# Second group norm's scale and bias moved into the centring pass, residual add handed to GpSimd, and the surrounding schedule shifted by one pair

A Trainium2 kernel in raw Bass, reviewed for correctness before it was run.

## The reference

~~~python
import numpy as np
import jax
import jax.numpy as jnp
def _softmax(x, axis=-1):
    return jax.nn.softmax(x, axis=axis)
def _gelu(x):
    return jax.nn.gelu(x, approximate=True)
def _silu(x):
    return jax.nn.silu(x)
def _sigmoid(x):
    return jax.nn.sigmoid(x)
def _layernorm(x, axis=-1, eps=1e-05):
    m = jnp.mean(x, axis=axis, keepdims=True)
    v = jnp.var(x, axis=axis, keepdims=True)
    return (x - m) / jnp.sqrt(v + eps)
def _scatter_add(tgt, idx, src, axis=0):
    return tgt.at[idx].add(src)
def _segment_sum(src, seg, n):
    return jax.ops.segment_sum(src, seg, n)
kernel_name = 'mk_conv_preact_d1_conv_nchw256_r4_664ca6'
def setup_inputs(seed: int=0):
    np.random.seed(seed)
    _w = jnp.asarray
    def _rec_inputs():
        import jax
        import jax.numpy as jnp
        _gk = jax.random.key(seed)
        x = -0.0003929 + 0.9999 * jax.random.normal(jax.random.fold_in(_gk, 1), (16, 64, 16, 16), jnp.float32)
        return x
    x = _rec_inputs()
    def _L0_conv_setup():
        import jax, jax.numpy as jnp
        import numpy as np
        HEADS = 8
        DIM_HEAD = 16
        DIM = 64
        HIDDEN = HEADS * DIM_HEAD
        EPS = 1e-05
        def group_norm(x, w, b, groups, eps=EPS):
            B, C, H, W = x.shape
            xg = x.reshape(B, groups, C // groups, H, W)
            mu = xg.mean(axis=(2, 3, 4), keepdims=True)
            var = xg.var(axis=(2, 3, 4), keepdims=True)
            xg = (xg - mu) * jax.lax.rsqrt(var + eps)
            x = xg.reshape(B, C, H, W)
            return x * w[None, :, None, None] + b[None, :, None, None]
        key = jax.random.key(seed)
        ks = jax.random.split(key, 4)
        B, H, W = (16, 16, 16)
        x = jax.random.normal(ks[0], (B, DIM, H, W), dtype=jnp.float32)
        qkv_w = jax.random.normal(ks[1], (3 * HIDDEN, DIM), dtype=jnp.float32) * 0.02
        qkv_b = jnp.zeros((3 * HIDDEN,), dtype=jnp.float32)
        out_w = jax.random.normal(ks[2], (DIM, HIDDEN), dtype=jnp.float32) * 0.02
        out_b = jnp.zeros((DIM,), dtype=jnp.float32)
        gn1_w = jnp.ones((DIM,), dtype=jnp.float32)
        gn1_b = jnp.zeros((DIM,), dtype=jnp.float32)
        gn2_w = jnp.ones((DIM,), dtype=jnp.float32)
        gn2_b = jnp.zeros((DIM,), dtype=jnp.float32)
        return {'x': x, 'gn1_w': gn1_w, 'gn1_b': gn1_b, 'qkv_w': qkv_w, 'qkv_b': qkv_b, 'out_w': out_w, 'out_b': out_b, 'gn2_w': gn2_w, 'gn2_b': gn2_b}
    _L0_conv_all = _L0_conv_setup()
    _L0_conv_in = {k: v for k, v in _L0_conv_all.items() if k in ('gn1_w', 'gn1_b', 'qkv_w', 'qkv_b', 'out_w', 'out_b', 'gn2_w', 'gn2_b')}
    del _L0_conv_all
    return {'x': x, 'L0_conv_gn1_w': _L0_conv_in['gn1_w'], 'L0_conv_gn1_b': _L0_conv_in['gn1_b'], 'L0_conv_qkv_w': _L0_conv_in['qkv_w'], 'L0_conv_qkv_b': _L0_conv_in['qkv_b'], 'L0_conv_out_w': _L0_conv_in['out_w'], 'L0_conv_out_b': _L0_conv_in['out_b'], 'L0_conv_gn2_w': _L0_conv_in['gn2_w'], 'L0_conv_gn2_b': _L0_conv_in['gn2_b']}
def reference(x, L0_conv_gn1_w, L0_conv_gn1_b, L0_conv_qkv_w, L0_conv_qkv_b, L0_conv_out_w, L0_conv_out_b, L0_conv_gn2_w, L0_conv_gn2_b):
    import jax
    import jax.numpy as jnp
    def _L0_conv_ref(x, gn1_w, gn1_b, qkv_w, qkv_b, out_w, out_b, gn2_w, gn2_b):
        import jax, jax.numpy as jnp
        import numpy as np
        HEADS = 8
        DIM_HEAD = 16
        DIM = 64
        HIDDEN = HEADS * DIM_HEAD
        EPS = 1e-05
        def group_norm(x, w, b, groups, eps=EPS):
            B, C, H, W = x.shape
            xg = x.reshape(B, groups, C // groups, H, W)
            mu = xg.mean(axis=(2, 3, 4), keepdims=True)
            var = xg.var(axis=(2, 3, 4), keepdims=True)
            xg = (xg - mu) * jax.lax.rsqrt(var + eps)
            x = xg.reshape(B, C, H, W)
            return x * w[None, :, None, None] + b[None, :, None, None]
        B, C, H, W = x.shape
        n = H * W
        scale = DIM_HEAD ** (-0.5)
        res = x
        xn = group_norm(x, gn1_w, gn1_b, 32)
        qkv = jnp.einsum('oc,bchw->bohw', qkv_w, xn) + qkv_b[None, :, None, None]
        q, k, v = jnp.split(qkv, 3, axis=1)
        q = q.reshape(B, HEADS, DIM_HEAD, n) * scale
        k = k.reshape(B, HEADS, DIM_HEAD, n)
        v = v.reshape(B, HEADS, DIM_HEAD, n)
        q_norm = jax.nn.softmax(q, axis=-1)
        k_norm = jax.nn.softmax(k, axis=-2)
        context = jnp.einsum('bhdn,bhen->bhde', k_norm, v)
        out = jnp.einsum('bhde,bhdn->bhen', context, q_norm)
        out = out.reshape(B, HIDDEN, H, W)
        out = jnp.einsum('oc,bchw->bohw', out_w, out) + out_b[None, :, None, None]
        out = group_norm(out, gn2_w, gn2_b, 1)
        return out + res
    def _gn(v, G=32, eps=1e-05):
        B_, C_, H_, W_ = v.shape
        g = v.reshape(B_, G, C_ // G, H_, W_)
        m = jnp.mean(g, axis=(2, 3, 4), keepdims=True)
        s = jnp.var(g, axis=(2, 3, 4), keepdims=True)
        return ((g - m) / jnp.sqrt(s + eps)).reshape(v.shape)
    def _ln_c(v, eps=1e-06):
        m = jnp.mean(v, axis=1, keepdims=True)
        s = jnp.var(v, axis=1, keepdims=True)
        return (v - m) / jnp.sqrt(s + eps)
    def _ln_t(v, eps=1e-05):
        m = jnp.mean(v, axis=-1, keepdims=True)
        s = jnp.var(v, axis=-1, keepdims=True)
        return (v - m) / jnp.sqrt(s + eps)
    def _to_tokens(v):
        B_, C_, H_, W_ = v.shape
        return v.reshape(B_, C_, H_ * W_).transpose(0, 2, 1)
    def _from_tokens(t, like):
        B_, C_, H_, W_ = like.shape
        return t.transpose(0, 2, 1).reshape(B_, C_, H_, W_)
    x = x + _L0_conv_ref(_gn(x), L0_conv_gn1_w, L0_conv_gn1_b, L0_conv_qkv_w, L0_conv_qkv_b, L0_conv_out_w, L0_conv_out_b, L0_conv_gn2_w, L0_conv_gn2_b)
    return x
_drawn_inputs = setup_inputs
def setup_inputs(seed=0):
    import zlib
    import numpy as np
    out = dict(_drawn_inputs(seed))
    spreads = {'L0_conv_gn1_w': (1.0, 0.6),
     'L0_conv_gn1_b': (0.0, 0.507),
     'L0_conv_qkv_b': (0.0, 0.1),
     'L0_conv_out_b': (0.0, 0.1),
     'L0_conv_gn2_w': (1.0, 0.2),
     'L0_conv_gn2_b': (0.0, 0.1)}
    factors = {'L0_conv_qkv_w': 3.233}
    for name, (base, spread) in spreads.items():
        noise = np.random.default_rng([zlib.crc32(name.encode()), seed]).standard_normal(out[name].shape)
        drawn = base * np.exp(spread * noise) if base else spread * noise
        out[name] = jnp.asarray(drawn.astype(out[name].dtype))
    for name, factor in factors.items():
        out[name] = (out[name] * factor).astype(out[name].dtype)
    return out
~~~

## The kernel before

This version passed the check below.

~~~python
import numpy as np
import concourse.bass as bass
import concourse.mybir as mybir
from contextlib import ExitStack
F32 = mybir.dt.float32
F32R = mybir.dt.float32r
ALU = mybir.AluOpType
ACT = mybir.ActivationFunctionType
AX = mybir.AxisListType
IMAGES, CHANNELS, SIDE = 16, 64, 16
PIX = SIDE * SIDE
HEADS, DIM = 8, 16
HIDDEN = HEADS * DIM
PAIRS = IMAGES // 2
P = 2 * CHANNELS
CHUNKS = PIX // 128
BLOCKS = 2 * CHUNKS
GROUPS = 32
GROUP_CH = CHANNELS // GROUPS
EPS = 1e-5
QSCALE = DIM ** -0.5
GROUPED = ((0, 1), (1, 4), (4, 8))
LAST = len(GROUPED) - 1
DMA = 16
GN1_W, GN1_B, OUT_B, GN2_W, GN2_B, LOW_ROW, PARAMS = range(7)
TILE = 64
TILES = HIDDEN // TILE
CENTER, AVG_IMAGE, MATRICES = slice(0, P), slice(P, 2 * P), 2 * P + TILE
HEAD_MASK = slice(2 * P, 2 * P + TILE)
Q, KV = slice(0, HIDDEN), slice(HIDDEN, 3 * HIDDEN)
FOLDS = CHANNELS + 1
IMAGE_SIZE = CHANNELS * PIX
EARLY = 2
WARM = (7, 4, 7, 4)
def attention_kernel(nc, x, params, weights, b_qkv, matrices, out):
    ctx = ExitStack()
    with ctx:
        def sb(name, shape, dt=F32):
            return ctx.enter_context(nc.sbuf_tensor(name, shape, dt))
        def sem(name):
            return ctx.enter_context(nc.semaphore(name))
        def bank(name, shape):
            return ctx.enter_context(nc.psum_tensor(name, shape, F32))
        x_sb = sb("x_sb", [P, PAIRS, PIX])
        par_avg = sb("par_avg", [P, PARAMS + P])
        par, avg_group = par_avg[:, 0:PARAMS], par_avg[:, PARAMS:PARAMS + P]
        mats = sb("mats", [P, MATRICES])
        w_all = sb("w_all", [P, 3 * HIDDEN + FOLDS])
        w_f, wo_sb = w_all[:, 0:3 * HIDDEN], w_all[:, 3 * HIDDEN:]
        brow = sb("brow", [P, 3 * HIDDEN])
        bhigh = sb("bhigh", [P, 3 * HIDDEN], F32R)
        bsplit = sb("bsplit", [P, 3 * HIDDEN], F32R)
        ones = sb("ones", [P, 128], F32R)
        scales = sb("scales", [P, PIX], F32R)
        xstat = sb("xstat", [P, PAIRS, 6])
        xmv = sb("xmv", [P, PAIRS, 2])
        dev = sb("dev", [P, PAIRS])
        dev2 = sb("dev2", [P, PAIRS])
        gvar = sb("gvar", [P, PAIRS])
        minus_mean_x = sb("minus_mean_x", [P, PAIRS])
        scaled_mean = sb("scaled_mean", [P, PAIRS])
        pow_in = sb("pow_in", [P, 2, PAIRS])
        rstd = sb("rstd", [P, 2, PAIRS])
        minus_half = sb("minus_half", [P, PAIRS])
        coef_a = sb("coef_a", [P, PAIRS])
        mean_a = sb("mean_a", [P, PAIRS])
        coef_b = sb("coef_b", [P, PAIRS])
        coef_p = sb("coef_p", [P, PAIRS])
        mean_r = sb("mean_r", [P, PAIRS])
        rest0 = sb("rest0", [P, PAIRS])
        xn = sb("xn", [P, 2, PIX])
        kmx = sb("kmx", [128, BLOCKS * HEADS])
        ek = sb("ek", [128, 2, BLOCKS * HIDDEN])
        tree = sb("tree", [128, BLOCKS * HEADS, 8])
        tree2 = sb("tree2", [128, BLOCKS * HEADS, 4])
        tree3 = sb("tree3", [128, BLOCKS * HEADS, 2])
        ks = sb("ks", [128, 2, BLOCKS * HEADS])
        rks = sb("rks", [128, BLOCKS * HEADS])
        vs = sb("vs", [128, 2, BLOCKS * HIDDEN])
        nqmax = sb("nqmax", [HIDDEN, 2, 2])
        eq = sb("eq", [HIDDEN, 2, 2, PIX])
        qs = sb("qs", [HIDDEN, 2, 2])
        rq = sb("rq", [HIDDEN, 2, 2])
        ctxm = sb("ctxm", [HIDDEN, 2, TILE])
        fold = sb("fold", [HIDDEN, 2, 2, FOLDS])
        obc = sb("obc", [P, 1])
        nb = sb("nb", [P, 2])
        oc = sb("oc", [P, 2, PIX])
        osq = sb("osq", [P, PIX])
        ssq = sb("ssq", [P, 2])
        ve = sb("ve", [P, 2])
        orstd = sb("orstd", [P, 2])
        coef_o = sb("coef_o", [P, 2])
        skip = sb("skip", [P, PAIRS, PIX])
        res = sb("res", [P, PAIRS, PIX])
        kv_ps = [bank(f"kv_ps{u}", [128, 2, CHUNKS, 2, HEADS, DIM]) for u in range(2)]
        q_ps = bank("q_ps", [128, 2, 2, PIX])
        o_ps = [bank(f"o_ps{u}", [128, 512]) for u in range(2)]
        MEAN, VAR = PIX + 2 * TILE, PIX + 2 * TILE + 1
        AVG, OBC = 512 - 2 * PAIRS, 512 - 2 * PAIRS - 1
        gavg_banks = (o_ps[0], o_ps[1], o_ps[1])
        x_in = [sem(f"x_in{n}") for n in range(len(GROUPED))]
        par_in, mats_in, w_in, b_in = (sem(n) for n in ("par_in", "mats_in", "w_in", "b_in"))
        half_ready, b_zero, ones_ready, scales_ready = sem("half_ready"), sem("b_zero"), sem("ones_ready"), sem("scales_ready")
        w_ready, bhigh_ready, b_ready = sem("w_ready"), sem("bhigh_ready"), sem("b_ready")
        wsum_step, wsum_ready = sem("wsum_step"), sem("wsum_ready")
        obc_ready = sem("obc_ready")
        xstat_ready, xmv_ready, gavg_done = sem("xstat_ready"), sem("xmv_ready"), sem("gavg_done")
        dev_ready, dev2_ready, gvar_ready = sem("dev_ready"), sem("dev2_ready"), sem("gvar_ready")
        mean_x_ready, scaled_ready = sem("mean_x_ready"), sem("scaled_ready")
        pow_ready, rstd_ready, mean_a_ready = sem("pow_ready"), sem("rstd_ready"), sem("mean_a_ready")
        pow0_ready, rstd0_ready, mean_r_ready = sem("pow0_ready"), sem("rstd0_ready"), sem("mean_r_ready")
        coef_ready, rest_ready = sem("coef_ready"), sem("rest_ready")
        xn_ready = [sem(f"xn_ready{u}") for u in range(2)]
        kv_done = [sem(f"kv_done{n}") for n in range(2)]
        q_done = [sem(f"q_done{n}") for n in range(2)]
        kmax_ready, ksub_ready, kexp_ready = sem("kmax_ready"), sem("ksub_ready"), sem("kexp_ready")
        tree_step = sem("tree_step")
        ksum_ready, rks_ready, vs_ready = sem("ksum_ready"), sem("rks_ready"), sem("vs_ready")
        qmax_ready, qexp_ready, rq_ready = sem("qmax_ready"), sem("qexp_ready"), sem("rq_ready")
        ctx_done, ctxm_ready, fold_done, fold_ready = (
            sem("ctx_done"), sem("ctxm_ready"), sem("fold_done"), sem("fold_ready"))
        out_done, nb_ready = sem("out_done"), sem("nb_ready")
        ssq_ready, oc_ready, var_done = sem("ssq_ready"), sem("oc_ready"), sem("var_done")
        ve_ready, gn2_ready, coef_o_ready = sem("ve_ready"), sem("gn2_ready"), sem("coef_o_ready")
        skip_ready, res_ready = sem("skip_ready"), sem("res_ready")
        stored = sem("stored")
        def rows(image):
            return slice(image * CHANNELS, (image + 1) * CHANNELS)
        def folded(image):
            return slice(image * FOLDS, (image + 1) * FOLDS)
        def context_of(r):
            return o_ps[r][:, PIX:PIX + 2 * TILE].rearrange("p (i d) -> p i d", i=2)
        def there(p):
            return 0 <= p < PAIRS
        def wait(eng, semaphore, value):
            if value > 0:
                eng.wait_ge(semaphore, value)
        def group_of(p):
            return next(g for g, (a, b) in enumerate(GROUPED) if p < b)
        def of(tensor, p):
            return tensor[:, p:p + 1]
        block = ctx.enter_context(nc.Block())
        @block.sync
        def _(sp):
            x_pair = x.rearrange("(p b) c n -> p (b c) n", b=2)
            o_pair = out.rearrange("(p b) c n -> p (b c) n", b=2)
            for n, (a, b) in enumerate(GROUPED):
                sp.dma_start(x_sb[:, a:b, :], x_pair[a:b].rearrange("p c n -> c p n")).then_inc(x_in[n], DMA)
                if n == 0:
                    sp.dma_start(w_all[:, 0:3 * HIDDEN + CHANNELS], weights).then_inc(w_in, DMA)
            for p in range(PAIRS):
                sp.wait_ge(res_ready, p + 1)
                sp.dma_start(o_pair[p], res[:, p, :]).then_inc(stored, DMA)
            sp.wait_ge(stored, DMA * PAIRS)
        @block.gpsimd
        def _(pool):
            nc.gpsimd.memset(brow[:], 0.0).then_inc(b_zero, 1)
            nc.gpsimd.memset(minus_half[:], -0.5).then_inc(half_ready, 1)
            nc.gpsimd.memset(scales[:].bitcast(F32), QSCALE).then_inc(scales_ready, 1)
            def group_rstd(g):
                a, b = GROUPED[g]
                pool.wait_ge(pow_ready, g + 1)
                nc.gpsimd.tensor_tensor(rstd[:, 1, a:b], pow_in[:, 1, a:b], minus_half[:, a:b],
                                        ALU.pow).then_inc(rstd_ready, 1)
            def residual_rstd():
                pool.wait_ge(pow0_ready, 1)
                nc.gpsimd.tensor_tensor(rstd[:, 0, :], pow_in[:, 0, :], minus_half[:],
                                        ALU.pow).then_inc(rstd0_ready, 1)
            def key_sums(p):
                if not 0 <= p < PAIRS - 1:
                    return
                r = p % 2
                pool.wait_ge(kexp_ready, p + 1)
                wait(pool, tree_step, 3 * p)
                e = ek[:, r, :].rearrange("p (g d) -> p g d", d=DIM)
                nc.gpsimd.tensor_tensor(tree[:], e[:, :, 0:8], e[:, :, 8:16], ALU.add).then_inc(tree_step, 1)
                pool.wait_ge(tree_step, 3 * p + 1)
                nc.gpsimd.tensor_tensor(tree2[:], tree[:, :, 0:4], tree[:, :, 4:8],
                                        ALU.add).then_inc(tree_step, 1)
                pool.wait_ge(tree_step, 3 * p + 2)
                wait(pool, ksum_ready, p)
                nc.gpsimd.tensor_tensor(tree3[:], tree2[:, :, 0:2], tree2[:, :, 2:4],
                                        ALU.add).then_inc(tree_step, 1)
                pool.wait_ge(tree_step, 3 * p + 3)
                wait(pool, rks_ready, p - 1)
                nc.gpsimd.tensor_tensor(ks[:, r, :], tree3[:, :, 0], tree3[:, :, 1],
                                        ALU.add).then_inc(ksum_ready, 1)
            def gn2_scale(p):
                if not there(p):
                    return
                r = p % 2
                pool.wait_ge(ve_ready, p + 1)
                wait(pool, coef_o_ready, p - 1)
                nc.gpsimd.tensor_tensor(orstd[:, r:r + 1], ve[:, r:r + 1], minus_half[:, 0:1],
                                        ALU.pow).then_inc(gn2_ready, 1)
            def residual(p):
                if not there(p):
                    return
                pool.wait_ge(rest_ready, 1)
                nc.gpsimd.tensor_scalar(skip[:, p, :], x_sb[:, p, :], of(coef_p, p), of(rest0, p),
                                        ALU.mult, ALU.add).then_inc(skip_ready, 1)
            pool.wait_ge(half_ready, 1)
            group_rstd(0)
            group_rstd(1)
            key_sums(0)
            key_sums(1)
            key_sums(2)
            group_rstd(2)
            residual_rstd()
            for i in range(3, PAIRS):
                gn2_scale(i - 3)
                key_sums(i)
                residual(i - 3)
            gn2_scale(PAIRS - 3)
            residual(PAIRS - 3)
            residual(PAIRS - 2)
            residual(PAIRS - 1)
            gn2_scale(PAIRS - 2)
            gn2_scale(PAIRS - 1)
        @block.scalar
        def _(act):
            act.dma_start(par_avg[:], params).then_inc(par_in, DMA)
            act.wait_ge(b_zero, 1)
            act.dma_start(brow[0:97:32, :], b_qkv).then_inc(b_in, DMA)
            act.dma_start(mats[:], matrices).then_inc(mats_in, DMA)
            act.preload_act_table(ACT.Exp)
            def bias_high():
                act.wait_ge(b_in, DMA)
                nc.scalar.activation(bhigh[:], brow[:], ACT.Copy).then_inc(bhigh_ready, 1)
            def affine(p):
                if not EARLY <= p < PAIRS:
                    return
                act.wait_ge(coef_ready, group_of(p) + 1)
                for image in range(2):
                    wait(act, kv_done[image], p - 1)
                    wait(act, q_done[image], p - 1)
                nc.scalar.activation(xn[:, p % 2, :], x_sb[:, p, :], ACT.Identity, bias=of(coef_b, p),
                                     scale=of(coef_a, p)).then_inc(xn_ready[p % 2], 1)
            def key_exp(p):
                if not there(p):
                    return
                r = p % 2
                act.wait_ge(ksub_ready, p + 1)
                nc.scalar.activation(ek[:, r, :], ek[:, r, :], ACT.Exp).then_inc(kexp_ready, 1)
            def query_exp(p):
                if not there(p):
                    return
                r = p % 2
                act.wait_ge(qmax_ready, p + 1)
                wait(act, out_done, p - 1)
                wait(act, rq_ready, p - 1)
                for image in range(2):
                    last = nc.scalar.activation(eq[:, r, image, :], q_ps[:, image, 0, :], ACT.Exp,
                                                bias=nqmax[:, r, image:image + 1],
                                                accum_out=qs[:, r, image:image + 1])
                last.then_inc(qexp_ready, 1)
            def fold_copy(p):
                if not there(p):
                    return
                r = p % 2
                act.wait_ge(fold_done, 2 * TILES * (p + 1))
                act.wait_ge(rq_ready, p + 1)
                wait(act, out_done, p - 1)
                for image in range(2):
                    last = nc.scalar.activation(fold[:, r, image, :], o_ps[r][:, folded(image)],
                                                ACT.Copy, scale=rq[:, r, image:image + 1])
                last.then_inc(fold_ready, 1)
            def squares(p):
                if not there(p):
                    return
                r = p % 2
                act.wait_ge(out_done, p + 1)
                act.wait_ge(nb_ready, p + 1)
                wait(act, var_done, p - 1)
                nc.scalar.activation(osq[:], o_ps[r][:, 0:PIX], ACT.Square, bias=of(nb, r),
                                     accum_out=of(ssq, r)).then_inc(ssq_ready, 1)
            def centred(p):
                if not there(p):
                    return
                r = p % 2
                wait(act, res_ready, p - 1)
                nc.scalar.activation(oc[:, r, :], o_ps[r][:, 0:PIX], ACT.Identity,
                                     bias=of(nb, r)).then_inc(oc_ready, 1)
            bias_high()
            key_exp(0)
            query_exp(0)
            for i in range(1, PAIRS):
                affine(i + 1)
                fold_copy(i - 2)
                key_exp(i)
                squares(i - 2)
                centred(i - 2)
                query_exp(i)
            fold_copy(PAIRS - 2)
            squares(PAIRS - 2)
            centred(PAIRS - 2)
            fold_copy(PAIRS - 1)
            squares(PAIRS - 1)
            centred(PAIRS - 1)
        @block.tensor
        def _(pe):
            def warm_up(count, to):
                for n in range(count):
                    nc.tensor.matmul(to, ones[:], ones[:].unsqueeze(1).broadcast_to([P, 4, 128]),
                                     start=True, stop=True, skip_group_check=True)
            def group_average(g):
                a, b = GROUPED[g]
                pe.wait_ge(xmv_ready, g + 1)
                if g == 2:
                    pe.wait_ge(pow_ready, 2)
                    pe.wait_ge(obc_ready, 1)
                ins = nc.tensor.matmul(gavg_banks[g][:, AVG:AVG + 2 * (b - a)], avg_group,
                                       xmv[:, a:b, :], start=True, stop=True, skip_group_check=True)
                if g == 1:
                    pe.wait_ge(mats_in, DMA)
                    ins = nc.tensor.matmul(gavg_banks[g][:, OBC:OBC + 1], mats[:, CENTER],
                                           par[:, OUT_B:OUT_B + 1], start=True, stop=True,
                                           skip_group_check=True)
                ins.then_inc(gavg_done, 1)
            def bias(p):
                r = p % 2
                wait(pe, vs_ready, p - 1)
                pe.wait_ge(b_ready, 1)
                for image in range(2):
                    nc.tensor.matmul(kv_ps[r][:, image, :, :, :, :], ones[rows(image), :],
                                     bsplit[rows(image), KV].unsqueeze(1).broadcast_to(
                                         [CHANNELS, CHUNKS, 2 * HIDDEN]),
                                     start=True, stop=False, skip_group_check=True)
            def keys_values(p):
                if not there(p):
                    return
                r = p % 2
                pe.wait_ge(xn_ready[r], p // 2 + 1)
                for chunk in range(CHUNKS):
                    for image in range(2):
                        ins = nc.tensor.matmul(kv_ps[r][:, image, chunk, :, :, :],
                                               xn[rows(image), r, chunk * 128:(chunk + 1) * 128],
                                               w_f[rows(image), KV], start=False, stop=(chunk == CHUNKS - 1),
                                               skip_group_check=True)
                        if chunk == CHUNKS - 1:
                            ins.then_inc(kv_done[image], 1)
            def queries(p):
                if not there(p):
                    return
                r = p % 2
                wait(pe, qexp_ready, p)
                pe.wait_ge(b_ready, 1)
                pe.wait_ge(w_ready, 1)
                pe.wait_ge(scales_ready, 1)
                for image in range(2):
                    nc.tensor.matmul(q_ps[:, image, 0, :], bsplit[rows(image), Q], scales[rows(image), 0:PIX],
                                     start=True, stop=False, skip_group_check=True)
                for image in range(2):
                    nc.tensor.matmul(q_ps[:, image, 0, :], w_f[rows(image), Q], xn[rows(image), r, :],
                                     start=False, stop=True, skip_group_check=True).then_inc(q_done[image], 1)
            def context(p):
                if not there(p):
                    return
                r = p % 2
                pe.wait_ge(vs_ready, p + 1)
                wait(pe, ve_ready, p - 1)
                if p < 2:
                    pe.wait_ge(pow_ready, 2 * p + 1)
                for image in range(2):
                    for chunk in range(CHUNKS):
                        for t in range(TILES):
                            part = slice(t * TILE, (t + 1) * TILE)
                            blk = (image * CHUNKS + chunk) * HIDDEN
                            cols = slice(blk + t * TILE, blk + (t + 1) * TILE)
                            ins = nc.tensor.matmul(context_of(r)[part, image, :], vs[:, r, cols], ek[:, r, cols],
                                                   start=(image == 0 and chunk == 0), stop=(chunk == CHUNKS - 1),
                                                   skip_group_check=True)
                            if image == 1 and chunk == CHUNKS - 1:
                                ins.then_inc(ctx_done, 1)
            def folds(p):
                if not there(p):
                    return
                pe.wait_ge(ctxm_ready, p + 1)
                wait(pe, wsum_ready, 1)
                for image in range(2):
                    for t in range(TILES):
                        part = slice(t * TILE, (t + 1) * TILE)
                        nc.tensor.matmul(o_ps[p % 2][part, folded(image)], ctxm[part, image, :], wo_sb[part, :],
                                         start=(image == 0), stop=True,
                                         skip_group_check=True).then_inc(fold_done, 1)
            def means(p):
                if not there(p):
                    return
                r = p % 2
                pe.wait_ge(fold_ready, p + 1)
                for image in range(2):
                    nc.tensor.matmul(o_ps[r][rows(image), MEAN:MEAN + 1],
                                           qs[:, r, image:image + 1].broadcast_to([HIDDEN, CHANNELS]),
                                           fold[:, r, image, CHANNELS:FOLDS], start=True, stop=True,
                                           skip_group_check=True)
            def outputs(p):
                if not there(p):
                    return
                r = p % 2
                pe.wait_ge(fold_ready, p + 1)
                pe.wait_ge(qexp_ready, p + 1)
                for image in range(2):
                    ins = nc.tensor.matmul(o_ps[r][rows(image), 0:PIX], fold[:, r, image, 0:CHANNELS],
                                           eq[:, r, image, :], start=True, stop=True, skip_group_check=True)
                ins.then_inc(out_done, 1)
            def variance(p):
                if not there(p):
                    return
                r = p % 2
                pe.wait_ge(ssq_ready, p + 1)
                pe.wait_ge(oc_ready, p + 1)
                nc.tensor.matmul(o_ps[r][:, VAR:VAR + 1], mats[:, AVG_IMAGE], of(ssq, r),
                                 start=True, stop=True, skip_group_check=True).then_inc(var_done, 1)
            early = kv_ps[1][:, 0, :, :, :, :]
            pe.wait_ge(ones_ready, 1)
            warm_up(WARM[0], early)
            pe.wait_ge(par_in, DMA)
            group_average(0)
            warm_up(WARM[1], early)
            bias(0)
            pe.wait_ge(w_in, DMA)
            keys_values(0)
            group_average(1)
            queries(0)
            warm_up(WARM[2], early)
            bias(1)
            keys_values(1)
            queries(1)
            warm_up(WARM[3], o_ps[0][:])
            for i in range(1, PAIRS + 1):
                folds(i - 2)
                if 2 <= i < PAIRS:
                    queries(i)
                means(i - 2)
                outputs(i - 2)
                if i + 1 < PAIRS:
                    bias(i + 1)
                    keys_values(i + 1)
                variance(i - 2)
                if i == 1:
                    group_average(2)
                context(i - 1)
            folds(PAIRS - 1)
            means(PAIRS - 1)
            outputs(PAIRS - 1)
            variance(PAIRS - 1)
        @block.vector
        def _(dve):
            nc.vector.memset(ones[:].bitcast(F32), 1.0).then_inc(ones_ready, 1)
            def raw_stats(p):
                dve.wait_ge(x_in[group_of(p)], DMA)
                nc.vector.bn_stats(xstat[:, p, :], x_sb[:, p, :]).then_inc(xstat_ready, 1)
            def channel_moments(g):
                a, b = GROUPED[g]
                for p in range(a, b):
                    dve.wait_ge(xstat_ready, p + 1)
                    ins = nc.vector.bn_aggr(xmv[:, p, :], xstat[:, p, :])
                ins.then_inc(xmv_ready, 1)
            def group_variance(g):
                a, b = GROUPED[g]
                avg = gavg_banks[g][:, AVG:AVG + 2 * (b - a)].rearrange("p (a t) -> p a t", t=2)
                dve.wait_ge(gavg_done, g + 1)
                nc.vector.tensor_tensor(dev[:, a:b], xmv[:, a:b, 0], avg[:, :, 0],
                                        ALU.subtract).then_inc(dev_ready, 1)
                nc.vector.tensor_scalar(minus_mean_x[:, a:b], avg[:, :, 0], -1.0, None,
                                        ALU.mult).then_inc(mean_x_ready, 1)
                dve.wait_ge(dev_ready, g + 1)
                if b - a == 1:
                    nc.vector.tensor_scalar(gvar[:, a:b], dev[:, a:b], dev[:, a:b], avg[:, 0, 1:2], ALU.mult,
                                            ALU.add).then_inc(gvar_ready, 1)
                else:
                    nc.vector.tensor_tensor(dev2[:, a:b], dev[:, a:b], dev[:, a:b],
                                            ALU.mult).then_inc(dev2_ready, 1)
                    dve.wait_ge(dev2_ready, g)
                    nc.vector.tensor_tensor(gvar[:, a:b], dev2[:, a:b], avg[:, :, 1],
                                            ALU.add).then_inc(gvar_ready, 1)
                dve.wait_ge(gvar_ready, g + 1)
                nc.vector.tensor_scalar(pow_in[:, 1, a:b], gvar[:, a:b], 1.0 + EPS, EPS * EPS,
                                        ALU.mult, ALU.add).then_inc(pow_ready, 1)
                dve.wait_ge(mean_x_ready, g + 1)
                dve.wait_ge(par_in, DMA)
                nc.vector.tensor_scalar(scaled_mean[:, a:b], minus_mean_x[:, a:b], par[:, GN1_W:GN1_W + 1],
                                        None, ALU.mult).then_inc(scaled_ready, 1)
            def group_coefficients(g):
                a, b = GROUPED[g]
                dve.wait_ge(rstd_ready, g + 1)
                dve.wait_ge(scaled_ready, g + 1)
                if b - a == 1:
                    nc.vector.tensor_scalar(coef_a[:, a:b], rstd[:, 1, a:b], par[:, GN1_W:GN1_W + 1], None,
                                            ALU.mult)
                    nc.vector.tensor_scalar(coef_b[:, a:b], rstd[:, 1, a:b], scaled_mean[:, a:b],
                                            par[:, GN1_B:GN1_B + 1], ALU.mult,
                                            ALU.add).then_inc(coef_ready, 1)
                else:
                    nc.vector.tensor_tensor(mean_a[:, a:b], rstd[:, 1, a:b], scaled_mean[:, a:b],
                                            ALU.mult).then_inc(mean_a_ready, 1)
                    nc.vector.tensor_scalar(coef_a[:, a:b], rstd[:, 1, a:b], par[:, GN1_W:GN1_W + 1], None,
                                            ALU.mult)
                    dve.wait_ge(mean_a_ready, g)
                    nc.vector.tensor_scalar(coef_b[:, a:b], mean_a[:, a:b], par[:, GN1_B:GN1_B + 1], None,
                                            ALU.add).then_inc(coef_ready, 1)
            def residual_variance():
                nc.vector.tensor_scalar(pow_in[:, 0, :], gvar[:], EPS, None, ALU.add).then_inc(pow0_ready, 1)
            def residual_coefficients():
                dve.wait_ge(rstd0_ready, 1)
                nc.vector.tensor_tensor(mean_r[:], rstd[:, 0, :], minus_mean_x[:],
                                        ALU.mult).then_inc(mean_r_ready, 1)
                nc.vector.tensor_scalar(coef_p[:], rstd[:, 0, :], 1.0, None, ALU.add)
                dve.wait_ge(mean_r_ready, 1)
                nc.vector.tensor_scalar(rest0[:], mean_r[:], par[:, GN2_B:GN2_B + 1], None,
                                        ALU.add).then_inc(rest_ready, 1)
            def affine(p):
                dve.wait_ge(coef_ready, group_of(p) + 1)
                nc.vector.tensor_scalar(xn[:, p, :], x_sb[:, p, :], of(coef_a, p), of(coef_b, p), ALU.mult,
                                        ALU.add).then_inc(xn_ready[p], 1)
            def prepare_weights():
                dve.wait_ge(w_in, DMA)
                nc.vector.tensor_scalar(w_f[:, Q], w_f[:, Q], QSCALE, None, ALU.mult).then_inc(w_ready, 1)
            def sum_output_weights():
                nc.vector.tensor_reduce(wo_sb[:, CHANNELS:FOLDS], wo_sb[:, 0:CHANNELS], AX.X,
                                        ALU.add).then_inc(wsum_step, 1)
            def mean_output_weights():
                dve.wait_ge(wsum_step, 1)
                nc.vector.tensor_scalar(wo_sb[:, CHANNELS:FOLDS], wo_sb[:, CHANNELS:FOLDS], 1.0 / IMAGE_SIZE,
                                        None, ALU.mult).then_inc(wsum_ready, 1)
            def prepare_bias():
                dve.wait_ge(bhigh_ready, 1)
                nc.vector.scalar_tensor_tensor(out=bsplit[:], in0=bhigh[:].bitcast(F32),
                                               scalar=par[:, LOW_ROW:LOW_ROW + 1], in1=brow[:],
                                               op0=ALU.mult, op1=ALU.add).then_inc(b_ready, 1)
            def spread(t):
                return t.rearrange("p (b g) -> p b g", b=BLOCKS).unsqueeze(3).broadcast_to(
                    [128, BLOCKS, HEADS, DIM])
            def per_head(t):
                return t.rearrange("p (b g d) -> p b g d", b=BLOCKS, g=HEADS)
            def half_of(p, n):
                return kv_ps[p % 2][:].rearrange("p i c t g d -> p (i c) t g d")[:, :, n, :, :]
            def key_max(p):
                if not there(p):
                    return
                for image in range(2):
                    dve.wait_ge(kv_done[image], p + 1)
                wait(dve, ksub_ready, p)
                nc.vector.tensor_reduce(kmx[:], half_of(p, 0), AX.X, ALU.max).then_inc(kmax_ready, 1)
            def key_shift(p):
                if not there(p):
                    return
                r = p % 2
                dve.wait_ge(kmax_ready, p + 1)
                wait(dve, ctx_done, TILES * (p - 1))
                nc.vector.tensor_tensor(per_head(ek[:, r, :]), half_of(p, 0), spread(kmx[:]),
                                        ALU.subtract).then_inc(ksub_ready, 1)
            def query_max(p):
                if not there(p):
                    return
                for image in range(2):
                    dve.wait_ge(q_done[image], p + 1)
                wait(dve, qexp_ready, p - 1)
                nc.vector.tensor_reduce(nqmax[:, p % 2, :], q_ps[:, :, 0, :], AX.X, ALU.max,
                                        negate=True).then_inc(qmax_ready, 1)
            def key_norm(p):
                if not there(p):
                    return
                dve.wait_ge(ksum_ready, p + 1)
                wait(dve, vs_ready, p)
                nc.vector.reciprocal(rks[:], ks[:, p % 2, :]).then_inc(rks_ready, 1)
            def last_key_sums():
                p = PAIRS - 1
                dve.wait_ge(kexp_ready, p + 1)
                dve.wait_ge(rks_ready, p - 1)
                nc.vector.tensor_reduce(ks[:, p % 2, :], ek[:, p % 2, :].rearrange("p (g d) -> p g d", d=DIM),
                                        AX.X, ALU.add).then_inc(ksum_ready, 1)
            def scale_values(p):
                if not there(p):
                    return
                r = p % 2
                dve.wait_ge(rks_ready, p + 1)
                wait(dve, ctx_done, TILES * (p - 1))
                nc.vector.tensor_tensor(per_head(vs[:, r, :]), half_of(p, 1), spread(rks[:]),
                                        ALU.mult).then_inc(vs_ready, 1)
            def query_norm(p):
                if not there(p):
                    return
                r = p % 2
                dve.wait_ge(qexp_ready, p + 1)
                wait(dve, fold_ready, p - 1)
                nc.vector.reciprocal(rq[:, r, :], qs[:, r, :]).then_inc(rq_ready, 1)
            def mask_context(p):
                if not there(p):
                    return
                r = p % 2
                dve.wait_ge(ctx_done, TILES * (p + 1))
                wait(dve, fold_done, 2 * TILES * p)
                nc.vector.tensor_tensor(ctxm[:], context_of(r),
                                        mats[:, HEAD_MASK].unsqueeze(1).broadcast_to([P, 2, TILE]),
                                        ALU.mult).then_inc(ctxm_ready, 1)
            def output_bias():
                dve.wait_ge(gavg_done, 2)
                nc.vector.tensor_copy(obc[:], gavg_banks[1][:, OBC:OBC + 1]).then_inc(obc_ready, 1)
            def minus_mean(p):
                if not there(p):
                    return
                r = p % 2
                wait(dve, obc_ready, 1)
                dve.wait_ge(out_done, p + 1)
                wait(dve, oc_ready, p - 1)
                nc.vector.tensor_tensor(of(nb, r), obc[:], o_ps[r][:, MEAN:MEAN + 1],
                                        ALU.subtract).then_inc(nb_ready, 1)
            def variance_eps(p):
                if not there(p):
                    return
                r = p % 2
                dve.wait_ge(var_done, p + 1)
                wait(dve, gn2_ready, p - 1)
                nc.vector.tensor_scalar(of(ve, r), o_ps[r][:, VAR:VAR + 1], 1.0 / PIX, EPS, ALU.mult,
                                        ALU.add).then_inc(ve_ready, 1)
            def output_scale(p):
                if not there(p):
                    return
                r = p % 2
                dve.wait_ge(gn2_ready, p + 1)
                nc.vector.tensor_scalar(of(coef_o, r), of(orstd, r), par[:, GN2_W:GN2_W + 1], None,
                                        ALU.mult).then_inc(coef_o_ready, 1)
            def finish(p):
                if not there(p):
                    return
                r = p % 2
                dve.wait_ge(coef_o_ready, p + 1)
                dve.wait_ge(oc_ready, p + 1)
                dve.wait_ge(skip_ready, p + 1)
                nc.vector.scalar_tensor_tensor(out=res[:, p, :], in0=oc[:, r, :], scalar=of(coef_o, r),
                                               in1=skip[:, p, :], op0=ALU.mult,
                                               op1=ALU.add).then_inc(res_ready, 1)
            raw_stats(0)
            channel_moments(0)
            group_variance(0)
            prepare_bias()
            group_coefficients(0)
            affine(0)
            for p in range(1, 4):
                raw_stats(p)
            channel_moments(1)
            prepare_weights()
            key_max(0)
            group_variance(1)
            key_shift(0)
            group_coefficients(1)
            affine(1)
            query_max(0)
            output_bias()
            sum_output_weights()
            raw_stats(4)
            mean_output_weights()
            key_max(1)
            key_shift(1)
            key_norm(0)
            scale_values(0)
            query_max(1)
            for p in range(5, PAIRS):
                raw_stats(p)
            channel_moments(2)
            query_norm(0)
            for i in range(2, PAIRS):
                key_max(i)
                variance_eps(i - 3)
                mask_context(i - 2)
                if i == 3:
                    group_coefficients(2)
                key_shift(i)
                key_norm(i - 1)
                scale_values(i - 1)
                minus_mean(i - 2)
                query_max(i)
                query_norm(i - 1)
                if i == 2:
                    group_variance(2)
                    residual_variance()
                if i == 3:
                    residual_coefficients()
                if i < PAIRS - 1:
                    output_scale(i - 3)
                    finish(i - 3)
            last_key_sums()
            variance_eps(PAIRS - 3)
            key_norm(PAIRS - 1)
            scale_values(PAIRS - 1)
            mask_context(PAIRS - 2)
            output_scale(PAIRS - 4)
            finish(PAIRS - 4)
            minus_mean(PAIRS - 2)
            query_norm(PAIRS - 1)
            mask_context(PAIRS - 1)
            output_scale(PAIRS - 3)
            finish(PAIRS - 3)
            variance_eps(PAIRS - 2)
            minus_mean(PAIRS - 1)
            output_scale(PAIRS - 2)
            finish(PAIRS - 2)
            variance_eps(PAIRS - 1)
            output_scale(PAIRS - 1)
            finish(PAIRS - 1)
def kernel(**inputs):
    import concourse.bacc as bacc
    from concourse.bass_utils import run_bass_kernel_spmd
    arr = {k: np.ascontiguousarray(v) for k, v in inputs.items()}
    c = np.arange(P)
    names = ("gn1_w", "gn1_b", "out_b", "gn2_w", "gn2_b")
    low_row = np.where(c % 64 < 32, 0.0, -1.0).astype(np.float32)
    params = np.stack([np.concatenate([arr["L0_conv_" + n]] * 2) for n in names] + [low_row], axis=1)
    group = (c[:, None] // GROUP_CH == c[None, :] // GROUP_CH) / GROUP_CH
    image = (c[:, None] // CHANNELS == c[None, :] // CHANNELS) / CHANNELS
    heads = c[:, None] % TILE // DIM == c[None, :TILE] // DIM
    matrices = np.concatenate([np.eye(P) - image, image, heads], axis=1).astype(np.float32)
    data = {
        "x": arr["x"].reshape(IMAGES, CHANNELS, PIX),
        "params": np.concatenate([params, group.astype(np.float32)], axis=1),
        "weights": np.concatenate([np.concatenate([arr["L0_conv_qkv_w"].T] * 2), arr["L0_conv_out_w"].T], axis=1),
        "b_qkv": np.stack([arr["L0_conv_qkv_b"]] * 4),
        "matrices": matrices,
    }
    nc = bacc.Bacc("TRN2", target_bir_lowering=False, num_devices=1)
    args = [nc.dram_tensor(n + "_dram", a.shape, mybir.dt.from_np(a.dtype), kind="ExternalInput").ap()
            for n, a in data.items()]
    out = nc.dram_tensor("out_dram", (IMAGES, CHANNELS, PIX), F32, kind="ExternalOutput").ap()
    attention_kernel(nc, *args, out)
    r = run_bass_kernel_spmd(nc, [{n + "_dram": a for n, a in data.items()}], core_ids=[0])
    return r.results[0]["out_dram"].reshape(IMAGES, CHANNELS, SIDE, SIDE)
~~~

## The change

The output stage used to centre the projection on ScalarE and then scale it and add the skip on VectorE. Here VectorE computes `bias_o = coef_o * nb`, and `centred` applies scale and bias in one activation straight from PSUM, so only a plain add is left. That add moves to GpSimd for the first seven pairs, and VectorE keeps the last pair under its own semaphore. Because `centred` now needs the variance, it runs one trip later, and the PSUM reuse wait in `context` moves to `oc_ready`.

~~~diff
--- before.py
+++ after.py
@@ -90,8 +90,9 @@
         ssq = sb("ssq", [P, 2])
         ve = sb("ve", [P, 2])
         orstd = sb("orstd", [P, 2])
         coef_o = sb("coef_o", [P, 2])
+        bias_o = sb("bias_o", [P, 2])
         skip = sb("skip", [P, PAIRS, PIX])
         res = sb("res", [P, PAIRS, PIX])
         kv_ps = [bank(f"kv_ps{u}", [128, 2, CHUNKS, 2, HEADS, DIM]) for u in range(2)]
         q_ps = bank("q_ps", [128, 2, 2, PIX])
@@ -122,10 +123,11 @@
             sem("ctx_done"), sem("ctxm_ready"), sem("fold_done"), sem("fold_ready"))
         out_done, nb_ready = sem("out_done"), sem("nb_ready")
         ssq_ready, oc_ready, var_done = sem("ssq_ready"), sem("oc_ready"), sem("var_done")
         ve_ready, gn2_ready, coef_o_ready = sem("ve_ready"), sem("gn2_ready"), sem("coef_o_ready")
+        bias_o_ready = sem("bias_o_ready")
         skip_ready, res_ready = sem("skip_ready"), sem("res_ready")
-        stored = sem("stored")
+        last_res_ready, stored = sem("last_res_ready"), sem("stored")
         def rows(image):
             return slice(image * CHANNELS, (image + 1) * CHANNELS)
         def folded(image):
             return slice(image * FOLDS, (image + 1) * FOLDS)
@@ -149,9 +151,12 @@
                 sp.dma_start(x_sb[:, a:b, :], x_pair[a:b].rearrange("p c n -> c p n")).then_inc(x_in[n], DMA)
                 if n == 0:
                     sp.dma_start(w_all[:, 0:3 * HIDDEN + CHANNELS], weights).then_inc(w_in, DMA)
             for p in range(PAIRS):
-                sp.wait_ge(res_ready, p + 1)
+                if p < PAIRS - 1:
+                    sp.wait_ge(res_ready, p + 1)
+                else:
+                    sp.wait_ge(last_res_ready, 1)
                 sp.dma_start(o_pair[p], res[:, p, :]).then_inc(stored, DMA)
             sp.wait_ge(stored, DMA * PAIRS)
         @block.gpsimd
         def _(pool):
@@ -193,8 +198,15 @@
                 pool.wait_ge(ve_ready, p + 1)
                 wait(pool, coef_o_ready, p - 1)
                 nc.gpsimd.tensor_tensor(orstd[:, r:r + 1], ve[:, r:r + 1], minus_half[:, 0:1],
                                         ALU.pow).then_inc(gn2_ready, 1)
+            def finish(p):
+                if not there(p):
+                    return
+                pool.wait_ge(oc_ready, p + 1)
+                pool.wait_ge(skip_ready, p + 1)
+                nc.gpsimd.tensor_tensor(res[:, p, :], oc[:, p % 2, :], skip[:, p, :],
+                                        ALU.add).then_inc(res_ready, 1)
             def residual(p):
                 if not there(p):
                     return
                 pool.wait_ge(rest_ready, 1)
@@ -210,15 +222,19 @@
             residual_rstd()
             for i in range(3, PAIRS):
                 gn2_scale(i - 3)
                 key_sums(i)
+                finish(i - 4)
                 residual(i - 3)
             gn2_scale(PAIRS - 3)
             residual(PAIRS - 3)
+            finish(PAIRS - 4)
             residual(PAIRS - 2)
             residual(PAIRS - 1)
             gn2_scale(PAIRS - 2)
+            finish(PAIRS - 3)
             gn2_scale(PAIRS - 1)
+            finish(PAIRS - 2)
         @block.scalar
         def _(act):
             act.dma_start(par_avg[:], params).then_inc(par_in, DMA)
             act.wait_ge(b_zero, 1)
@@ -278,25 +294,28 @@
             def centred(p):
                 if not there(p):
                     return
                 r = p % 2
+                act.wait_ge(bias_o_ready, p + 1)
+                act.wait_ge(coef_o_ready, p + 1)
                 wait(act, res_ready, p - 1)
-                nc.scalar.activation(oc[:, r, :], o_ps[r][:, 0:PIX], ACT.Identity,
-                                     bias=of(nb, r)).then_inc(oc_ready, 1)
+                nc.scalar.activation(oc[:, r, :], o_ps[r][:, 0:PIX], ACT.Identity, bias=of(bias_o, r),
+                                     scale=of(coef_o, r)).then_inc(oc_ready, 1)
             bias_high()
             key_exp(0)
             query_exp(0)
             for i in range(1, PAIRS):
                 affine(i + 1)
                 fold_copy(i - 2)
                 key_exp(i)
                 squares(i - 2)
-                centred(i - 2)
+                centred(i - 3)
                 query_exp(i)
             fold_copy(PAIRS - 2)
+            centred(PAIRS - 3)
             squares(PAIRS - 2)
+            fold_copy(PAIRS - 1)
             centred(PAIRS - 2)
-            fold_copy(PAIRS - 1)
             squares(PAIRS - 1)
             centred(PAIRS - 1)
         @block.tensor
         def _(pe):
@@ -358,9 +377,9 @@
                 if not there(p):
                     return
                 r = p % 2
                 pe.wait_ge(vs_ready, p + 1)
-                wait(pe, ve_ready, p - 1)
+                wait(pe, oc_ready, p - 1)
                 if p < 2:
                     pe.wait_ge(pow_ready, 2 * p + 1)
                 for image in range(2):
                     for chunk in range(CHUNKS):
@@ -408,9 +427,8 @@
                 if not there(p):
                     return
                 r = p % 2
                 pe.wait_ge(ssq_ready, p + 1)
-                pe.wait_ge(oc_ready, p + 1)
                 nc.tensor.matmul(o_ps[r][:, VAR:VAR + 1], mats[:, AVG_IMAGE], of(ssq, r),
                                  start=True, stop=True, skip_group_check=True).then_inc(var_done, 1)
             early = kv_ps[1][:, 0, :, :, :, :]
             pe.wait_ge(ones_ready, 1)
@@ -619,20 +637,20 @@
                 if not there(p):
                     return
                 r = p % 2
                 dve.wait_ge(gn2_ready, p + 1)
+                wait(dve, oc_ready, p - 1)
                 nc.vector.tensor_scalar(of(coef_o, r), of(orstd, r), par[:, GN2_W:GN2_W + 1], None,
                                         ALU.mult).then_inc(coef_o_ready, 1)
-            def finish(p):
-                if not there(p):
-                    return
-                r = p % 2
                 dve.wait_ge(coef_o_ready, p + 1)
+                nc.vector.tensor_tensor(of(bias_o, r), of(coef_o, r), of(nb, r),
+                                        ALU.mult).then_inc(bias_o_ready, 1)
+            def last_finish():
+                p = PAIRS - 1
                 dve.wait_ge(oc_ready, p + 1)
                 dve.wait_ge(skip_ready, p + 1)
-                nc.vector.scalar_tensor_tensor(out=res[:, p, :], in0=oc[:, r, :], scalar=of(coef_o, r),
-                                               in1=skip[:, p, :], op0=ALU.mult,
-                                               op1=ALU.add).then_inc(res_ready, 1)
+                nc.vector.tensor_tensor(res[:, p, :], oc[:, p % 2, :], skip[:, p, :],
+                                        ALU.add).then_inc(last_res_ready, 1)
             raw_stats(0)
             channel_moments(0)
             group_variance(0)
             prepare_bias()
@@ -670,37 +688,31 @@
                 key_shift(i)
                 key_norm(i - 1)
                 scale_values(i - 1)
                 minus_mean(i - 2)
+                output_scale(i - 3)
                 query_max(i)
                 query_norm(i - 1)
                 if i == 2:
                     group_variance(2)
                     residual_variance()
                 if i == 3:
                     residual_coefficients()
-                if i < PAIRS - 1:
-                    output_scale(i - 3)
-                    finish(i - 3)
             last_key_sums()
             variance_eps(PAIRS - 3)
             key_norm(PAIRS - 1)
             scale_values(PAIRS - 1)
             mask_context(PAIRS - 2)
-            output_scale(PAIRS - 4)
-            finish(PAIRS - 4)
+            output_scale(PAIRS - 3)
             minus_mean(PAIRS - 2)
             query_norm(PAIRS - 1)
             mask_context(PAIRS - 1)
-            output_scale(PAIRS - 3)
-            finish(PAIRS - 3)
             variance_eps(PAIRS - 2)
             minus_mean(PAIRS - 1)
             output_scale(PAIRS - 2)
-            finish(PAIRS - 2)
             variance_eps(PAIRS - 1)
             output_scale(PAIRS - 1)
-            finish(PAIRS - 1)
+            last_finish()
 def kernel(**inputs):
     import concourse.bacc as bacc
     from concourse.bass_utils import run_bass_kernel_spmd
     arr = {k: np.ascontiguousarray(v) for k, v in inputs.items()}
~~~

## The check

The check is the build for the chip, then a run in the instruction-level simulator with its race detector on. The run must end, and the outputs must be finite and agree with the reference within bounds. The ways it can end:

A. it passes
B. a data race: two accesses to the same memory (SBUF, PSUM or DRAM) that nothing orders, a PSUM bank conflict among them
C. a semaphore race: a wait that different increments can meet, or an increment or clear that is not ordered with a wait and can change what the wait sees
D. deadlock or hang: instructions wait on each other for ever, whether the build finds the cycle, the simulator stops, or the run times out
E. NaN or inf turns up in an output or on the way
F. wrong values: finite, but they differ from the reference by more than the check allows
G. a read of memory that was never written or still holds another tile's data, or an access out of bounds
H. the build refuses the kernel: no space, an operand or instruction that the hardware rules do not allow, or a check of the builder such as low-precision accumulation
I. the chip stops the program with an error

## The review, before the run

**PSUM bank reuse (`o_ps[r]`), the riskiest area.** `centred(p)` now reads columns 0:256 after the variance, so the bank lives longer.
- The next writer is `context(p+2)`. Its wait `wait(pe, oc_ready, p - 1)` evaluates to `oc_ready >= p+1`, which means `centred(p)` is done. `folds(p+2)`, `means(p+2)` and `outputs(p+2)` follow it on TensorE.
- The dropped `ve_ready` wait is implied. `oc_ready` follows `bias_o_ready`, then `coef_o_ready`, `gn2_ready` and `ve_ready`, so VectorE's read of VAR is over as well.
- `variance(p)` lost its `oc_ready` wait. It still waits for `ssq_ready`, so `squares(p)` has left the bank. `minus_mean(p)` finished earlier, through `nb_ready`. `centred(p)` cannot start before `var_done`. While `variance(p)` runs, ScalarE may run `centred(p-1)`, which uses the other bank.
- The Trainium skill's PSUM page counts simultaneous reads by two engines in one bank and quadrant as a collision. `variance_eps(p)` strictly precedes `centred(p)`. `mask_context(p)` follows `context(p)`, which waited for `centred(p-2)`. `minus_mean(p)` precedes `squares(p)`. No pair overlaps.

**Small two-slot buffers.**
- `coef_o` and `bias_o`: the previous reader is `centred(p-2)`. `wait(dve, oc_ready, p - 1)` stands before both writes.
- `bias_o` reads `coef_o` after `dve.wait_ge(coef_o_ready, p + 1)`.
- `bias_o` reads `nb` with no direct `nb_ready` wait. The chain `nb_ready`, `ssq_ready`, `var_done`, `ve_ready`, `gn2_ready` orders it.
- `nb` is overwritten by `minus_mean(p+2)`, which waits `oc_ready >= p+1`. That covers both `squares(p)` and the `bias_o` read.
- `oc`: `centred(p)` waits `res_ready >= p-1`, so `finish(p-2)` has read the slot. For p=7 it needs 6, which `finish(5)` supplies.
- `orstd` and `ve` keep their old waits.

**Semaphore counts.**
- `res_ready` is incremented only by GpSimd. The loop gives `finish` 0 to 3 and the tail 4, 5 and 6, seven in all. SP waits for 1 to 7, then for `last_res_ready >= 1` from VectorE. No semaphore touched here gains a second incrementing engine.
- `centred`: 0 to 4 in the loop, then 5, 6, 7.
- `output_scale`: 0 to 4 in the loop, then 5, 6, 7.
- `gn2_scale` and `residual`: 0 to 7 each.

**Deadlock, steady state.** In trip i, `centred(i-3)` needs `output_scale(i-3)`. That needs `gn2_scale(i-3)` at the head of GpSimd trip i and `variance_eps(i-3)` earlier in VectorE trip i. `minus_mean(i-2)` comes before it on VectorE and needs `outputs(i-2)`, issued before `context(i-1)` blocks TensorE. `finish(i-5)`, needed for the `oc` slot, sits in GpSimd trip i-1 and needs only `centred(i-5)` and a ready skip. Nothing points forward.

**Deadlock, tail, the place deserving least trust.**
- `minus_mean(7)` precedes `output_scale(6)` on VectorE and needs `outputs(7)`, hence `fold_copy(7)`. The new ScalarE order puts `fold_copy(PAIRS - 1)` before `centred(PAIRS - 2)`, so no cycle forms.
- `context(7)` needs `oc_ready >= 6`. `centred(5)` runs after `fold_copy(6)` and needs `gn2_scale(5)`, which waits on `variance_eps(5)`; that stands before `mask_context(6)`.
- `squares(6)` follows `centred(5)`, whose `res_ready >= 4` comes from `finish(3)` in GpSimd's last loop trip.
- `gn2_scale(7)` sits behind `finish(5)`, which needs `oc_ready >= 6`, already met.
- `finish(6)` and `last_finish` need only `centred(6)`, `centred(7)` and ready skips.

**Operands.** ACT Identity with per-partition scale and bias is already used by `affine`. GpSimd touches only SBUF. `bias_o` adds 8 bytes per partition, and about 66 semaphores are in use. Every changed read has a prior write.

**Numerics.** `coef_o*o + coef_o*nb + skip` equals the old `(o + nb)*coef_o + skip` up to fp32 rounding.

Chances: A 91%, B 3%, C 1%, D 2%, E 0.5%, F 1%, G 0.5%, H 0.5%, I 0.5%.
Forecast: A

## The result

The version passed the check.

## An earlier try

An earlier version of this change failed with a semaphore race:

~~~text
SemaphoreRace: DVE (I-1156) increments semaphore 163:res_ready from 7 to 8 and is not ordered after SP (I-69)'s wait for it >= 7, which can be met by Pool (I-218) (incremented it to 7) and also by this update: on hardware the wait may pass after either.
~~~

From that version to this one:

~~~diff
--- before.py
+++ after.py
@@ -126,7 +126,7 @@
         ve_ready, gn2_ready, coef_o_ready = sem("ve_ready"), sem("gn2_ready"), sem("coef_o_ready")
         bias_o_ready = sem("bias_o_ready")
         skip_ready, res_ready = sem("skip_ready"), sem("res_ready")
-        stored = sem("stored")
+        last_res_ready, stored = sem("last_res_ready"), sem("stored")
         def rows(image):
             return slice(image * CHANNELS, (image + 1) * CHANNELS)
         def folded(image):
@@ -152,7 +152,10 @@
                 if n == 0:
                     sp.dma_start(w_all[:, 0:3 * HIDDEN + CHANNELS], weights).then_inc(w_in, DMA)
             for p in range(PAIRS):
-                sp.wait_ge(res_ready, p + 1)
+                if p < PAIRS - 1:
+                    sp.wait_ge(res_ready, p + 1)
+                else:
+                    sp.wait_ge(last_res_ready, 1)
                 sp.dma_start(o_pair[p], res[:, p, :]).then_inc(stored, DMA)
             sp.wait_ge(stored, DMA * PAIRS)
         @block.gpsimd
@@ -646,7 +649,7 @@
                 dve.wait_ge(oc_ready, p + 1)
                 dve.wait_ge(skip_ready, p + 1)
                 nc.vector.tensor_tensor(res[:, p, :], oc[:, p % 2, :], skip[:, p, :],
-                                        ALU.add).then_inc(res_ready, 1)
+                                        ALU.add).then_inc(last_res_ready, 1)
             raw_stats(0)
             channel_moments(0)
             group_variance(0)
~~~

## Which parts matter

Each of these was run through the same check:

- the change without its part at lines 217 to 284 (from `residual(PAIRS - 2)`) of the kernel before: deadlocked ("DeadlockException: Deadlock detected! / simulate(): machine quiescent with 10 timeline(s) still parked — deadlock: /   core 0 I-1122: parked on SemWait { wait: SyncWait { sync_type: semaphore, id: 157, ant_name: Some("var_done"), wait_mode: sem_ge_imm, wait_value: Some(8), wait_reg: None }, receive_overhead_ns: 11 }")

## Why

The change reverses one dependency. Before, `centred` came first and `variance` waited for it. Now `centred(p)` needs `coef_o` and `bias_o`, which need the variance. Every wait that relied on the old order had to turn with it.

**`variance` and `centred`.** The line `pe.wait_ge(oc_ready, p + 1)` is gone from `variance`. Kept, it would have closed a cycle at pair 0: `variance(0)` on TensorE waits for `oc_ready`, while `centred(0)` waits through `bias_o_ready`, `coef_o_ready`, `gn2_ready` and `ve_ready` for `var_done` (not run). `ssq_ready` still keeps `squares(p)` ahead of the matmul into the same bank.

**Reuse of `o_ps[r]`.** `context` now has `wait(pe, oc_ready, p - 1)`. For pair p+2 that is `oc_ready >= p+1`, so `centred(p)` has left the bank before `context(p+2)` and `folds(p+2)` write it. The old `ve_ready` wait would have let them in while `centred(p)` still reads columns 0 to 255 (not run).

**Stores.** SP waits `res_ready >= p + 1` for pairs 0 to 6, and only GpSimd's seven `finish` calls increment it. In the earlier try VectorE's `last_finish` raised `res_ready` too. It waits for `oc_ready >= 8`, hence for `centred(7)`, whose `res_ready` wait is for 6; that proves `finish(5)` done, not `finish(6)`. On GpSimd, `finish(PAIRS - 2)` even stands after `gn2_scale(PAIRS - 1)`, the last GpSimd scale that VectorE needs. VectorE could therefore supply the seventh increment, and SP could store pair 6 before it was written. The tool named exactly these parties: SP's wait for 7, Pool and DVE. `last_res_ready` gives the last pair its own counter, and the version passes.

**The GpSimd tail feeds the `oc` slots.** `centred(p)` waits `res_ready >= p-1`. The GpSimd loop gives `finish` 0 to 3, so the count stands at 4 without the tail. ScalarE's tail order is `centred(5)`, `squares(6)`, `fold_copy(7)`, `centred(6)`, `squares(7)`. `centred(5)` needs 4 and passes; `centred(6)` needs 5 and stops. `squares(7)` stands behind it, so `variance(7)` never runs. VectorE, further down its own list at `variance_eps(7)`, waits for `var_done >= 8`. That is the wait in the reported deadlock; no other wait on `var_done` asks for 8. With `finish(4)` still present, `centred(6)` would have had the fifth increment that it waits for, so the message fits a run in which all three tail calls were missing.

**ScalarE's tail order.** `fold_copy(PAIRS - 1)` now precedes `centred(PAIRS - 2)`. On VectorE `minus_mean(7)` stands before `output_scale(6)` and needs `outputs(7)`, which needs `fold_copy(7)`. In the other order `centred(6)` would hold up `fold_copy(7)` while waiting for `output_scale(6)`, which could not start (not run).

**Small slots and numerics.** `wait(dve, oc_ready, p - 1)` before `coef_o` also covers `bias_o` two pairs back. The new form computes `coef_o*o + coef_o*nb + skip`, the old result up to rounding.

**Not settled.** The run with a part left out removed the tail calls together with the changed body of `centred`, so it does not test the two new waits there alone. Which calls it dropped is read from the line range and the message. No run isolates the bank wait, the removed `variance` wait or the `fold_copy` swap.

## On a chip

The simulator pass leaves speed open: by the Trainium skill's SBUF page, a GpSimd instruction that reads SBUF and a VectorE instruction with two SBUF inputs lock each other out, and the `finish` add moved to GpSimd is such a reader. That page describes a stall, not wrong data. Nothing shown is a run on a chip, so neither the gain nor the chip's numbers are known.

## The review in hindsight

The forecast was right. The step that bears on the earlier failure was the count of incrementers: "`res_ready` is incremented only by GpSimd", with seven `finish` calls listed and SP's eighth wait on `last_res_ready`. The earlier try failed on just that point, and the review checked it engine by engine.

The tail count also held up: "For p=7 it needs 6, which `finish(5)` supplies". The run without the tail part deadlocked where that accounting puts it, since `centred(6)` needs a fifth increment.

The review also named the `fold_copy(PAIRS - 1)` move as what keeps the tail free of a cycle.

One gap is real but harmless. It closed `variance`'s dropped `oc_ready` wait only as a race question. It did not say that keeping the wait would deadlock at pair 0, because `centred` now follows the variance. Nor did it say why the last pair needs its own semaphore: `centred(7)` proves only `finish(5)` done, not `finish(6)`.

## What to carry to other kernels

When work is split between two engines, count who increments each semaphore. If a second engine raises a counter that a third waits on, check whether its increment can meet a wait meant for the first engine's work. Here a semaphore of its own, waited on separately, removed the race.

When calls move to another engine's list, count the increments they supply to buffer-reuse waits through the tail as well as the loop. A missing tail call can show up as a deadlock on a different engine and a different semaphore.
